# A change to a kernel

A Trainium2 kernel in raw Bass. Each change is traced through the code before it is run; then its result is given, and at the end why.

## The inputs

From the reference program:

~~~python
kernel_name = 'mk_gnn_resnorm_d1_gnn_r8_dae6a2'
_drawn_inputs = setup_inputs
def setup_inputs(seed: int=0):
    np.random.seed(seed)
    _w = jnp.asarray
    def _rec_inputs():
        import jax
        import jax.numpy as jnp
        _gk = jax.random.key(seed)
        x = -0.0005121 + 1.001 * jax.random.normal(jax.random.fold_in(_gk, 1), (6250, 64), jnp.float32)
        _s = jax.random.randint(jax.random.fold_in(_gk, 2), (100000,), 0, 6250, jnp.int32)
        _d = jax.random.randint(jax.random.fold_in(_gk, 3), (100000,), 0, 6250, jnp.int32)
        _loop = jnp.arange(6250, dtype=jnp.int32)
        src = jnp.concatenate([_s, _d, _loop])
        dst = jnp.concatenate([_d, _s, _loop])
        _o = jnp.argsort(dst, stable=True)
        src = src[_o]
        dst = dst[_o]
        return (x, src, dst)
    x, src, dst = _rec_inputs()
    def _L0_gnn_setup():
        import jax, jax.numpy as jnp
        import numpy as np
        N = 6250
        E = 100000
        IN_NF = 64
        HID = 128
        OUT_NF = 64
        L = 4
        EH = HID // 2
        C = 1.0
        def _w(k, shape):
            return jax.random.normal(k, shape, dtype=jnp.float32) / np.sqrt(shape[-2]).astype(np.float32)
        key = jax.random.key(seed)
        ks = jax.random.split(key, 10)
        h = jax.random.normal(ks[0], (N, IN_NF), dtype=jnp.float32)
        edges = jax.random.randint(ks[1], (2, E), 0, N, dtype=jnp.int32)
        return {'h': h, 'edges': edges, 'W_in': _w(ks[2], (IN_NF, HID)), 'b_in': jnp.zeros((HID,), jnp.float32), 'eW1': _w(ks[3], (L, 2 * HID, EH)), 'eb1': jnp.zeros((L, EH), jnp.float32), 'eW2': _w(ks[4], (L, EH, EH)), 'eb2': jnp.zeros((L, EH), jnp.float32), 'nW1': _w(ks[5], (L, HID + EH, HID)), 'nb1': jnp.zeros((L, HID), jnp.float32), 'nW2': _w(ks[6], (L, HID, HID)), 'nb2': jnp.zeros((L, HID), jnp.float32), 'W_out': _w(ks[7], (HID, OUT_NF)), 'b_out': jnp.zeros((OUT_NF,), jnp.float32)}
    _L0_gnn_all = _L0_gnn_setup()
    _L0_gnn_in = {k: v for k, v in _L0_gnn_all.items() if k in ('W_in', 'b_in', 'eW1', 'eb1', 'eW2', 'eb2', 'nW1', 'nb1', 'nW2', 'nb2', 'W_out', 'b_out')}
    del _L0_gnn_all
    return {'x': x, 'src': src, 'dst': dst, 'L0_gnn_W_in': _L0_gnn_in['W_in'], 'L0_gnn_b_in': _L0_gnn_in['b_in'], 'L0_gnn_eW1': _L0_gnn_in['eW1'], 'L0_gnn_eb1': _L0_gnn_in['eb1'], 'L0_gnn_eW2': _L0_gnn_in['eW2'], 'L0_gnn_eb2': _L0_gnn_in['eb2'], 'L0_gnn_nW1': _L0_gnn_in['nW1'], 'L0_gnn_nb1': _L0_gnn_in['nb1'], 'L0_gnn_nW2': _L0_gnn_in['nW2'], 'L0_gnn_nb2': _L0_gnn_in['nb2'], 'L0_gnn_W_out': _L0_gnn_in['W_out'], 'L0_gnn_b_out': _L0_gnn_in['b_out']}
def setup_inputs(seed=0):
    import zlib
    import numpy as np
    out = dict(_drawn_inputs(seed))
    spreads = {'L0_gnn_b_in': (0.0, 0.1),
     'L0_gnn_eb1': (0.0, 0.1),
     'L0_gnn_eb2': (0.0, 0.1),
     'L0_gnn_nb1': (0.0, 0.634),
     'L0_gnn_nb2': (0.0, 0.465),
     'L0_gnn_b_out': (0.0, 0.8)}
    factors = {}
    for name, (base, spread) in spreads.items():
        noise = np.random.default_rng([zlib.crc32(name.encode()), seed]).standard_normal(out[name].shape)
        drawn = base * np.exp(spread * noise) if base else spread * noise
        out[name] = jnp.asarray(drawn.astype(out[name].dtype))
    for name, factor in factors.items():
        out[name] = (out[name] * factor).astype(out[name].dtype)
    return out
~~~

## The kernel

This version passes the check below. Parts that the changes do not touch are left out, as marked.

~~~python
import concourse.bass as bass
from concourse import mybir
from contextlib import ExitStack
F32 = mybir.dt.float32
BF16 = mybir.dt.bfloat16
I32 = mybir.dt.int32
ALU = mybir.AluOpType
ACT = mybir.ActivationFunctionType
AX = mybir.AxisListType
DVE_ONLY = [mybir.EngineType.DVE]
ACT_ONLY = [mybir.EngineType.Activation]
P = 128
TPQ = 8
PPQ = TPQ // 2
DMA = 16
ROUND = 12582912.0
def done(n):
    return n + 1
def divisor(n, most, even_count=False):
    return max(d for d in range(1, most + 1) if n % d == 0 and not (even_count and (n // d) % 2))
def build_gnn(nc, x, src, dst, W_in, b_in, eW1, eb1, eW2, eb2, nW1, nb1, nW2, nb2, W_out, b_out, out):
    N, F = x.shape
    E = src.shape[0]
    H = W_in.shape[1]
    L, _, EH = eW1.shape
    assert H == P and EH * 2 == P and F == EH
    NT = divisor(N, P)
    NB = N // NT
    GT = divisor(NB, 5, even_count=True)
    NG = NB // GT
    NI = NB // 2
    NC = -(-E // P)
    CTAIL = E - (P - 1) * NC
    assert 0 < CTAIL <= NC and NC - CTAIL <= P
    SB = divisor(NC, 16, even_count=True)
    NBAT = NC // SB
    GPB = -(-SB // 2)
    CB = divisor(NC, P)
    MEAN = E / NB ** 2
    BT = -(-int((MEAN + MEAN ** 0.5) * NB) // P)
    BT += BT % 2
    C = BT * P // NB
    FASTT = NB * BT
    UNITS = [(u, min(TPQ, BT - u)) for u in range(0, BT, TPQ)]
    NU = len(UNITS)
    NQ = -(-((E + NB * (P - 1)) // P) // TPQ)
    NQ += NQ % 2
    T = NQ * TPQ
    TT = FASTT + 1 + T
    RBF, RBG = divisor(FASTT, P), divisor(T, P)
# ... lines 51 to 63 left out
    records = nc.dram_tensor("records", (P * TT, 2), I32).ap()
    cell_rows = nc.dram_tensor("cell_rows", (NC, P), F32).ap()
    dtile_rows = nc.dram_tensor("dtile_rows", (NC, P), BF16).ap()
    src_rows_d = nc.dram_tensor("src_rows_d", (FASTT, P), BF16).ap()
    dst_rows_d = nc.dram_tensor("dst_rows_d", (FASTT, P), BF16).ap()
    gen_rows_d = nc.dram_tensor("gen_rows_d", (T, P), BF16).ap()
    dst_table = nc.dram_tensor("dst_table", (N, EH), F32).ap()
    with ExitStack() as ctx:
        def sb(name, shape, dt, c=ctx):
            return c.enter_context(nc.sbuf_tensor(name, shape, dt))
        def sem(name, n=0):
            if n:
                return [ctx.enter_context(nc.semaphore(f"{name}{k}")) for k in range(n)]
            return ctx.enter_context(nc.semaphore(name))
# ... lines 78 to 106 left out
        g_dst = sb("g_dst", [P, T], I32)
        tile_bucket = sb("tile_bucket", [P, T], I32)
        trips = sb("trips", [P, 1], I32)
        with ExitStack() as early:
            tri = sb("tri", [P, P], F32, early)
            ones = sb("ones", [P, P], F32, early)
            before = sb("before", [P, 2, 2 * P], F32, early)
# ... lines 114 to 151 left out
            first = sb("first", [P, NB], F32, early)
            trips_i = sb("trips_i", [P, 2], I32, early)
            PADT = 512
# ... lines 155 to 166 left out
        agg = sb("agg", [P, NB, EH], F32)
# ... lines 168 to 178 left out
        idx_stage = sb("idx_stage", [P, 2, TPQ], I32)
        gath = sb("gath", [P, 2, TPQ * EH], F32)
        s1 = sb("s1", [P, 2, PPQ * P], F32)
        msg = sb("msg", [P, 2, TPQ, EH], F32)
        msg_r1 = sb("msg_r1", [P, 2, TPQ, EH], F32)
        msg3 = sb("msg3", [P, 2, TPQ, 3, EH], BF16)
        u_sb = sb("u_sb", [H, 2, NT], F32)
        stat = sb("stat", [P, 4, NB], F32)
        psum = ctx.enter_context(nc.psum_tensor("psum", [P, 8, 512], F32))
        def bank2(k):
            return psum[:, k:k + 2, :].rearrange("p b c -> p (b c)")
# ... lines 190 to 200 left out
        turn = sem("turn")
# ... lines 202 to 215 left out
        batch_done = sem("batch_done", 2)
        looked = sem("looked")
        grouped = sem("grouped")
        count_set = sem("count_set")
        look_read = sem("look_read")
        rk = sem("rk")
# ... lines 222 to 225 left out
        tile_step = sem("tile_step")
        weights, b2_step, b1_zero = sem("weights"), sem("b2_step"), sem("b1_zero")
        tab_ps, tab_sum, tab_hi, tab_r, tab_mid, tab_done = (sem(n) for n in
            ("tab_ps", "tab_sum", "tab_hi", "tab_r", "tab_mid", "tab_done"))
        table_out = sem("table_out", 2)
        ids_in, pick_ready, pick_t_ready = sem("ids_in", 2), sem("pick_ready", 2), sem("pick_t_ready", 2)
        rows_ready, pre_ready, s1_ready, z_ready = (sem(n, 2) for n in ("rows_ready", "pre_ready", "s1_ready", "z_ready"))
        hi_ready, msg3_ready, agg_ready = sem("hi_ready", 2), sem("msg3_ready", 2), sem("agg_ready", 2)
        msg_set = sem("msg_set")
        bucket_out = sem("bucket_out", 2)
        split_step = sem("split_step")
        g_ids_in, g_pick_ready, g_pick_t_ready = sem("g_ids_in", 2), sem("g_pick_ready", 2), sem("g_pick_t_ready", 2)
        g_rows_ready, g_idx_ready, gathered = sem("g_rows_ready", 2), sem("g_idx_ready", 2), sem("gathered", 2)
        g_pre_ready, g_s1_ready, g_z_ready = (sem(n, 2) for n in ("g_pre_ready", "g_s1_ready", "g_z_ready"))
        g_msg_ready, g_agg_ready, g_added = (sem(n, 2) for n in ("g_msg_ready", "g_agg_ready", "g_added"))
# ... lines 241 to 244 left out
        N_WEIGHTS = 11
        N_CONSTS = 7
        SU = NI * NU
        block = ctx.enter_context(nc.Block())
        def unit(i, n):
            return (i, n) if n >= 0 else (i - 1, n + 2 * NU)
        def over_units(eng, step, lag):
            for n in range(2 * NU):
                step(0, n, first=True)
            if NI > 1:
                with eng.Fori(1, NI) as i:
                    for n in range(2 * NU):
                        step(i, n)
            for n in range(lag):
                step(NI, n, last=True)
        @block.sync
        def _(sp):
            x_v = x.rearrange("(i p) f -> p i f", p=NT)
            sp.dma_start(x_sb[0:NT, :, :], x_v).then_inc(loaded, DMA)
            sp.dma_start(W_in_sb[:, :], W_in).then_inc(loaded, DMA)
            sp.dma_start(b_in_sb[:, :], b_in.rearrange("(h o) -> h o", o=1)).then_inc(loaded, DMA)
            sp.dma_start(W_out_sb[:, :], W_out).then_inc(loaded, DMA)
# ... lines 267 to 277 left out
            with sp.Fori(0, NBAT // 2) as j:
                for s in range(2):
                    at = bass.ds((2 * j + s) * SB, SB)
                    sp.wait_ge(batch_done[s], done(j))
                    sp.dma_start(cell_bc[:, s, :], cell_rows[at, :].rearrange("t p -> (t p)").partition_broadcast(P)).then_inc(bc_in[s], DMA)
                    sp.dma_start(dtile_bc[:, s, :], dtile_rows[at, :].rearrange("t p -> (t p)").partition_broadcast(NB)).then_inc(bc_in[s], DMA)
# ... lines 284 to 298 left out
            with sp.Fori(0, L) as l:
# ... lines 300 to 311 left out
                def ids(i, n, first=False, last=False):
                    b, (u, tiles) = n // NU, UNITS[n % NU]
                    s, cnt = n % 2, l * SU + i * NU + n // 2
                    sp.wait_ge(pick_ready[s], done(2 * cnt))
                    for k, d in enumerate((src_rows_d, dst_rows_d)):
                        sp.dma_start(ids_bc[:, s, k, 0:tiles * P],
                                     d[bass.ds((2 * i + b) * BT + u, tiles), :].rearrange("t p -> (t p)")
                                     .partition_broadcast(P)).then_inc(ids_in[s], DMA)
# ... lines 320 to 331 left out
                for s in range(2):
                    sp.wait_ge(pick_ready[s], done(2 * (l + 1) * SU))
                    sp.sem_inc(turn, 1)
                with sp.Fori(0, n_trips) as j:
                    for s in range(2):
                        it = l * n_trips + j
                        sp.wait_ge(g_pick_ready[s], done(it))
                        sp.dma_start(ids_bc[:, s, 0, :], gen_rows_d[bass.ds((2 * j + s) * TPQ, TPQ), :]
                                     .rearrange("t p -> (t p)").partition_broadcast(P)).then_inc(g_ids_in[s], DMA)
                for s in range(2):
                    sp.wait_ge(g_pick_ready[s], done((l + 1) * n_trips))
                    sp.sem_inc(turn, 1)
            sp.wait_ge(h_ready, (L + 1) * NB)
            sp.dma_start(x_fin[0:NT, :, :], x_v).then_inc(x_back, DMA)
            sp.wait_ge(o_ready, 1)
            sp.dma_start(out.rearrange("(i p) f -> p i f", p=NT), y[0:NT, :, :]).then_inc(stored, DMA)
            sp.wait_ge(stored, DMA)
        @block.gpsimd
        def _(pool):
            G = nc.gpsimd
            for to, pattern, b0, mult in ((lane, [[1, P]], 0, 0), (part, [[1, 1]], 0, 1), (tile_i, [[1, NB]], 0, 0),
                                          (col_no, [[1, NC]], P - NC, 0), (tile_no, [[1, T]], 0, 0)):
                G.iota(to[:, :], pattern, base=b0, channel_multiplier=mult,
                       allow_small_or_imprecise_dtypes=True).then_inc(consts, 1)
            G.memset(src_raw[:, :], N).then_inc(consts, 1)
            G.memset(dst_raw[:, :], 0).then_inc(consts, 1)
            G.memset(pads[:, :, 0], -1).then_inc(pad_set, 1)
            G.memset(pads[:, :, 1], 0).then_inc(pad_set, 1)
            pool.wait_ge(padded, DMA * -(-TT // PADT))
            with pool.Fori(0, NBAT // 2) as j:
                for s in range(2):
                    pool.wait_ge(staged[s], 3 * (j + 1))
                    pool.sem_inc(turn, 1)
                    for c in range(SB):
                        G.indirect_dma_start(
                            out=records, out_offset=bass.IndirectOffsetOnAxis(ap=pos_stage[:, s, c:c + 1], axis=0),
                            in_=rec_stage[:, s, c, :], in_offset=None).then_inc(scattered[s], DMA)
            pool.wait_ge(sorted_, 4)
            more = pool.value_load(trips[0:1, 0:1], min_val=1, max_val=NQ // 2 - 1)
            n_trips = more + 1
            with pool.Fori(0, L) as l:
                with pool.Fori(0, n_trips) as j:
                    for s in range(2):
                        pool.wait_ge(g_idx_ready[s], l * n_trips + j + 1)
                        pool.sem_inc(turn, 1)
                        for t in range(TPQ):
                            G.indirect_dma_start(
                                out=gath[:, s, t * EH:(t + 1) * EH], out_offset=None, in_=dst_table,
                                in_offset=bass.IndirectOffsetOnAxis(ap=idx_stage[:, s, t:t + 1], axis=0),
                            ).then_inc(gathered[s], DMA)
        @block.vector
        def _(v):
            V = nc.vector
            for s_ in (*pick_ready, *g_pick_ready, *g_added, *bucket_out, *batch_done, rk, tile_step, look_read, count_set, split_step):
                v.sem_inc(s_, done(0))
            n_seq = [0]
            def step(ins):
                n_seq[0] += 1
                ins.then_inc(seq, 1)
                v.wait_ge(seq, n_seq[0])
            def bc(ap, shape, *dims):
                for d in dims:
                    ap = ap.unsqueeze(d)
                return ap.to_broadcast(shape)
            v.wait_ge(consts, N_CONSTS)
            step(V.tensor_scalar(ident[:, :], lane[:, :], part[:, 0:1], None, ALU.is_equal))
            step(V.tensor_copy(ident_b[:, :], ident[:, :]))
            step(V.tensor_scalar(tri[:, :], lane[:, :], part[:, 0:1], None, ALU.is_gt))
            step(V.memset(ones[:, :], 1.0))
            step(V.memset(ones_b[:, :], 1.0))
# ... lines 402 to 410 left out
            def tile_of(to, f, tmp, size=NT):
                step(V.tensor_scalar(tmp, f, 1.0 / size, -(size - 1) / (2.0 * size), ALU.mult, ALU.add))
                step(V.tensor_scalar(to, tmp, ROUND, -ROUND, ALU.add, ALU.add))
# ... lines 414 to 428 left out
            def one_hots(s, at, sems):
                for oh, t in ((oh_dt, dtile), (oh_st, stile)):
                    V.tensor_tensor(oh[:, s, :, :], bc(tile_i[:, :], [P, SB, NB], 1),
                                    bc(t[:, at], [P, SB, NB], 2), ALU.is_equal).then_inc(sems[s], 1)
# ... lines 433 to 458 left out
            RK = GPB + 6
            def batch(j, s, first_time=False):
                n_rk = (2 * j + s) * RK
                at = bass.ds((2 * j + s) * SB, SB)
                one_hots(s, at, oh_ready)
                v.wait_ge(bc_in[s], 2 * DMA * (j + 1))
                V.tensor_scalar(oh_d[:, s, :], dtile_bc[:, s, :], part[0:NB, 0:1], None,
                                ALU.is_equal).then_inc(oh_ready[s], 1)
                for g in range(GPB):
                    c0 = 2 * g
                    k = min(2, SB - c0)
                    gs = (s * GPB + g) % 2
                    n = (2 * j + s) * GPB + g
                    v.wait_ge(grouped, n + 1)
                    v.wait_ge(count_set, done(n))
                    V.tensor_tensor(look[:, 1 - gs, 0, :], look[:, gs, 0, :], group_ps[gs], ALU.add).then_inc(count_set, 1)
                    for m in range(k):
                        V.scalar_tensor_tensor(eq[:, m, 0:(m + 1) * P], cell_bc[:, s, c0 * P:(c0 + m + 1) * P],
                                               cell[:, bass.ds((2 * j + s) * SB + c0 + m, 1)], before[:, m, 0:(m + 1) * P],
                                               ALU.is_equal, ALU.mult, accum_out=r_in[:, s, c0 + m:c0 + m + 1])
                    v.wait_ge(looked, n + 1)
                    V.tensor_tensor(prod[:, gs, 0:k, :, :],
                                    look_ps[:, gs, 0:k * 2 * NB].rearrange("p (c w i) -> p c w i", w=2, i=NB),
                                    bc(oh_st[:, s, c0:c0 + k, :], [P, k, 2, NB], 2), ALU.mult).then_inc(look_read, 1)
                    v.wait_ge(look_read, done(n + 1))
                    V.reduce_sum(r_cell[:, s, c0:c0 + k, :], prod[:, gs, 0:k, :, :], AX.X).then_inc(rk, 1)
                v.wait_ge(rk, done(n_rk + GPB))
                base_at = r_cell[:, s, 0:SB, 1]
                V.tensor_tensor(f_d[:, :], base[:, at], base_at, ALU.subtract)
                V.tensor_tensor(f_r[:, :], r_cell[:, s, 0:SB, 0], r_in[:, s, :], ALU.add).then_inc(rk, 1)
                v.wait_ge(rk, done(n_rk + GPB + 1))
                V.scalar_tensor_tensor(f_t[:, :], f_r[:, :], float(C), f_d[:, :], ALU.is_lt, ALU.mult)
                V.tensor_tensor(f_u[:, :], f_r[:, :], base_at, ALU.add).then_inc(rk, 1)
                v.wait_ge(rk, done(n_rk + GPB + 2))
                V.tensor_tensor(f_lin[:, :], f_t[:, :], f_u[:, :], ALU.add).then_inc(rk, 1)
                v.wait_ge(rk, done(n_rk + GPB + 3))
                V.tensor_scalar(f_lo[:, :], f_lin[:, :], P - 1, None, ALU.bitwise_and).then_inc(rk, 1)
                V.tensor_scalar(f_hi[:, :], f_lin[:, :], 7, None, ALU.logical_shift_right).then_inc(rk, 1)
                v.wait_ge(rk, done(n_rk + GPB + 5))
                if not first_time:
                    v.wait_ge(scattered[s], DMA * SB * j)
                V.scalar_tensor_tensor(pos_stage[:, s, :], f_lo[:, :], float(TT), f_hi[:, :],
                                       ALU.mult, ALU.add).then_inc(staged[s], 1)
                V.tensor_copy(f_d[:, 0:1], f_d[:, 0:1]).then_inc(rk, 1)
                v.wait_ge(rk, done(n_rk + RK))
                v.sem_inc(batch_done[s], 1)
# ... lines 505 to 513 left out
            def transposed(k, r, n):
                v.wait_ge(t_done, k)
                if k > 3:
                    v.wait_ge(t_out, DMA * (k - 3))
                V.tensor_copy(rows_t[0:r, 0:n * P], t_ps[0:r, 0:n * P]).then_inc(t_copied, 1)
# ... lines 519 to 535 left out
            with v.Fori(0, L) as l:
                v.wait_ge(weights, DMA * N_WEIGHTS * (l + 1))
                B2 = 8
                def b2(k, ins):
                    ins.then_inc(b2_step, 1)
                    v.wait_ge(b2_step, l * B2 + k)
# ... lines 542 to 549 left out
                for g in range(NG + 2):
# ... lines 551 to 558 left out
                    if 1 <= g <= NG:
# ... lines 560 to 563 left out
                        V.tensor_tensor(tab_r1[0:NT, s, :, :], tab_f[0:NT, s, :, :], table[0:NT, at, 0, :],
                                        ALU.subtract).then_inc(tab_r, 1)
                    if g >= 2:
                        s, n, at = g % 2, l * NG + g - 2, slice((g - 2) * GT, (g - 1) * GT)
                        v.wait_ge(tab_mid, n + 1)
                        V.tensor_tensor(table[0:NT, at, 2, :], tab_r1[0:NT, s, :, :], table[0:NT, at, 1, :],
                                        ALU.subtract).then_inc(tab_done, 1)
                def cells(i, n, first=False, last=False):
                    if not last:
                        b, (u, tiles) = n // NU, UNITS[n % NU]
                        s, cnt = n % 2, l * SU + i * NU + n // 2
                        v.wait_ge(ids_in[s], 2 * DMA * (cnt + 1))
                        v.wait_ge(pre_ready[s], done(cnt))
                        for k in range(2):
                            V.tensor_scalar(pick[:, s, k, 0:tiles * P], ids_bc[:, s, k, 0:tiles * P], part[:, 0:1], None,
                                            ALU.is_equal).then_inc(pick_ready[s], 1)
                    if not (first and n < 2) and not (last and n > 1):
                        i2, n2 = unit(i, n - 2)
                        tiles, s, cnt = UNITS[n2 % NU][1], n2 % 2, l * SU + i2 * NU + n2 // 2
                        m2 = 2 * (l * 2 * SU + i2 * 2 * NU + n2)
                        v.wait_ge(hi_ready[s], cnt + 1)
                        V.tensor_tensor(msg_r1[:, s, 0:tiles, :], msg[:, s, 0:tiles, :], msg3[:, s, 0:tiles, 0, :],
                                        ALU.subtract).then_inc(split_step, 1)
                        v.wait_ge(split_step, done(m2 + 1))
                        V.tensor_copy(msg3[:, s, 0:tiles, 1, :], msg_r1[:, s, 0:tiles, :]).then_inc(split_step, 1)
                    if not (first and n < 1) and not (last and n > 0):
                        i1, n1 = unit(i, n - 1)
                        b, (u, tiles) = n1 // NU, UNITS[n1 % NU]
                        s, cnt = n1 % 2, l * SU + i1 * NU + n1 // 2
                        v.wait_ge(agg_ready[s], done(cnt))
                        V.tensor_tensor(pick_t[:, s, 0:tiles, :], bc(lane[:, :], [P, tiles, P], 1),
                                        bc(recv[:, bass.ds((2 * i1 + b) * BT + u, tiles)], [P, tiles, P], 2),
                                        ALU.is_equal).then_inc(pick_t_ready[s], 1)
                    if not (first and n < 2) and not (last and n > 1):
                        i2, n2 = unit(i, n - 2)
                        tiles, s = UNITS[n2 % NU][1], n2 % 2
                        v.wait_ge(split_step, done(m2 + 2))
                        V.tensor_tensor(msg3[:, s, 0:tiles, 2, :], msg_r1[:, s, 0:tiles, :], msg3[:, s, 0:tiles, 1, :],
                                        ALU.subtract).then_inc(msg3_ready[s], 1)
                    if not (first and n < 3) and not (last and n > 2):
                        i3, n3 = unit(i, n - 3)
                        if n3 % NU == NU - 1:
                            b = n3 // NU
                            cnt3 = l * SU + i3 * NU + n3 // 2
                            v.wait_ge(agg_ready[n3 % 2], done(cnt3 + 1))
                            V.reduce_sum(agg[:, bass.ds(2 * i3 + b, 1), :].rearrange("p o e -> p (o e)"),
                                         agg_ps[:, b, 0:3 * EH].rearrange("p (k e) -> p e k", e=EH),
                                         AX.X).then_inc(bucket_out[b], 1)
                over_units(v, cells, 3)
                more = v.value_load(trips[0:1, 0:1], min_val=1, max_val=NQ // 2 - 1)
                n_trips = more + 1
                v.wait_ge(bucket_out[0], done((l + 1) * NI))
                v.wait_ge(bucket_out[1], done((l + 1) * NI))
                def prepare(q, it, s):
                    v.wait_ge(g_ids_in[s], DMA * (it + 1))
                    v.wait_ge(g_pre_ready[s], done(it))
                    V.tensor_scalar(pick[:, s, 0, :], ids_bc[:, s, 0, :], part[:, 0:1], None,
                                    ALU.is_equal).then_inc(g_pick_ready[s], 1)
                    v.wait_ge(g_agg_ready[s], done(it))
                    V.tensor_tensor(pick_g[:, s, :, :], bc(lane[:, :], [P, TPQ, P], 1),
                                    bc(g_recv[:, bass.ds(q * TPQ, TPQ)], [P, TPQ, P], 2),
                                    ALU.is_equal).then_inc(g_pick_t_ready[s], 1)
                def add(q, it, s):
                    _, bucket = nc.values_load_multi_w_load_instructions(
                        tile_bucket[0:1, bass.ds(q * TPQ, TPQ)], engines=DVE_ONLY, min_val=0, max_val=NB - 1,
                        skip_runtime_bounds_check_because="a count of buckets that end before is 0 to NB - 1")
                    v.wait_ge(g_agg_ready[s], done(it + 1))
                    for k in range(TPQ):
                        if k:
                            v.wait_ge(g_added[s], done(it * TPQ + k))
                        else:
                            v.wait_ge(g_added[1 - s], done((it + s) * TPQ))
                        where = agg[:, bass.ds(bucket[k], 1), :].rearrange("p o e -> p (o e)")
                        V.tensor_tensor(where, where, agg_ps[:, s, k * EH:(k + 1) * EH], ALU.add).then_inc(g_added[s], 1)
# ... lines 638 to 666 left out
            Y, SQ, ST = y[0:NT, :, :], sq[0:NT, :, :], stat[0:NT, :, :]
# ... lines 668 to 678 left out
        def _(act):
            A = nc.scalar
# ... lines 681 to 686 left out
            for g in range(NG):
# ... lines 688 to 694 left out
                A.activation(hT[:, g * GT * NT:(g + 1) * GT * NT].rearrange("h (i c) -> h i c", c=NT),
                             grp_ps[s][:, 0:GT * P].rearrange("h (i c) -> h i c", c=P)[:, :, 0:NT],
                             ACT.Identity, bias=b_in_sb[:, 0:1]).then_inc(h_ready, GT)
            def batch(j, s, first_time=False):
                if not first_time:
                    act.wait_ge(scattered[s], DMA * SB * j)
                at = bass.ds((2 * j + s) * SB, SB)
                A.copy(rec_stage[:, s, :, 0], src_raw[:, at]).then_inc(staged[s], 1)
                A.copy(rec_stage[:, s, :, 1], dst_raw[:, at]).then_inc(staged[s], 1)
            act.wait_ge(look_ready, 1)
            for s in range(2):
                batch(0, s, first_time=True)
            with act.Fori(1, NBAT // 2) as j:
                for s in range(2):
                    batch(j, s)
            act.wait_ge(sorted_, 4)
            with act.Fori(0, L) as l:
                for g in range(NG + 1):
                    if g < NG:
                        act.wait_ge(tab_sum, l * NG + g + 1)
                        A.copy(table[0:NT, g * GT:(g + 1) * GT, 0, :], tab_f[0:NT, g % 2, :, :]).then_inc(tab_hi, 1)
                    if g:
                        act.wait_ge(tab_r, l * NG + g)
                        A.copy(table[0:NT, (g - 1) * GT:g * GT, 1, :], tab_r1[0:NT, (g - 1) % 2, :, :]).then_inc(tab_mid, 1)
                act.wait_ge(tab_done, (l + 1) * NG)
                def bucket_rows(i, b):
                    A.copy(rows[0:NT, b, :, :], table[0:NT, bass.ds(2 * i + b, 1), :, 0:EH]
                           .rearrange("p o k e -> p (o k) e")).then_inc(rows_ready[b], 1)
                def cells(i, n, first=False, last=False):
                    if not last:
                        s, cnt = n % 2, l * SU + i * NU + n // 2
                        tiles = UNITS[n % NU][1]
                        act.wait_ge(pre_ready[s], done(cnt + 1))
                        act.wait_ge(z_ready[s], done(cnt))
                        A.activation(s1[:, s, 0:tiles // 2 * P], pre_ps[:, s, 0:tiles // 2 * P],
                                     ACT.Silu).then_inc(s1_ready[s], 1)
                        if n % NU == NU - 1:
                            bucket_rows(i + 1, n // NU)
                    if not (first and n < 1) and not (last and n > 0):
                        i1, n1 = unit(i, n - 1)
                        tiles, s, cnt = UNITS[n1 % NU][1], n1 % 2, l * SU + i1 * NU + n1 // 2
                        act.wait_ge(z_ready[s], done(cnt + 1))
                        act.wait_ge(agg_ready[s], done(cnt))
                        A.activation(msg[:, s, 0:tiles, :].rearrange("p t e -> p (t e)"), z_ps[:, s, 0:tiles * EH],
                                     ACT.Silu).then_inc(msg_set, 1)
                        m1 = l * 2 * SU + i1 * 2 * NU + n1
                        act.wait_ge(msg_set, m1 + 1)
                        A.copy(msg3[:, s, 0:tiles, 0, :], msg[:, s, 0:tiles, :]).then_inc(hi_ready[s], 1)
                for b in range(2):
                    bucket_rows(0, b)
                over_units(act, cells, 1)
                more = act.value_load(trips[0:1, 0:1], min_val=1, max_val=NQ // 2 - 1)
                n_trips = more + 1
                def stage_indices(q, it, s):
                    act.wait_ge(g_pre_ready[s], done(it))
                    A.copy(idx_stage[:, s, :], g_dst[:, bass.ds(q * TPQ, TPQ)]).then_inc(g_idx_ready[s], 1)
                def stage_rows(q, it, s):
                    _, bucket = nc.values_load_multi_w_load_instructions(
                        tile_bucket[0:1, bass.ds(q * TPQ, TPQ)], engines=ACT_ONLY, min_val=0, max_val=NB - 1,
                        skip_runtime_bounds_check_because="a count of buckets that end before is 0 to NB - 1")
                    for k in range(TPQ):
                        A.copy(rows_g[0:NT, s, k, :, :],
                               table[0:NT, bass.ds(bucket[k], 1), :, 0:EH].rearrange("p o k e -> p (o k) e"),
                               ).then_inc(g_rows_ready[s], 1)
                def silus(it, s, ahead=None):
                    act.wait_ge(g_pre_ready[s], done(it + 1))
                    act.wait_ge(g_z_ready[s], done(it))
                    A.activation(s1[:, s, :], pre_ps[:, s, :], ACT.Silu).then_inc(g_s1_ready[s], 1)
                    if ahead is not None:
                        stage_indices(ahead, it + 1, s)
                    act.wait_ge(g_z_ready[s], done(it + 1))
                    act.wait_ge(g_agg_ready[s], done(it))
                    A.activation(msg[:, s, :, :].rearrange("p t e -> p (t e)"), z_ps[:, s, :],
                                 ACT.Silu).then_inc(g_msg_ready[s], 1)
                    if ahead is not None:
                        stage_rows(ahead, it + 1, s)
                for s in range(2):
                    act.wait_ge(table_out[s], DMA * (NG // 2) * (l + 1))
                    stage_indices(s, l * n_trips, s)
                    stage_rows(s, l * n_trips, s)
                for s in range(2):
                    act.wait_ge(agg_ready[s], done((l + 1) * SU))
                with act.Fori(0, more) as j:
                    for s in range(2):
                        silus(l * n_trips + j, s, ahead=2 * j + 2 + s)
# ... lines 780 to 790 left out
        def _(pe):
            def mm(o, a, b, start=True, stop=True):
                return nc.tensor.matmul(o, a, b, start=start, stop=stop)
# ... lines 794 to 810 left out
            def transpose(k, a, r, n, i):
                pe.wait_ge(t_ready, k)
                if k > 1:
                    pe.wait_ge(t_copied, k - 1)
                for m in range(n):
                    last = mm(t_ps[0:r, m * P:(m + 1) * P], a[:, m * r:(m + 1) * r], i[:, :])
                last.then_inc(t_done, 1)
# ... lines 818 to 822 left out
            Z = zeros_b[:, 0:NB]
# ... lines 824 to 857 left out
            with pe.Fori(0, L) as l:
# ... lines 859 to 869 left out
                def before_silu(i, n):
                    b, (u, tiles) = n // NU, UNITS[n % NU]
                    s, cnt, half = n % 2, l * SU + i * NU + n // 2, tiles // 2 * P
                    pe.wait_ge(s1_ready[s], done(cnt))
                    pe.wait_ge(pick_ready[s], done(2 * (cnt + 1)))
                    pe.wait_ge(rows_ready[b], l * (NI + 1) + i + 1)
                    at = pieces(tiles, u)
                    ends = {h: max(k for k, p in enumerate(at) if p[0] == h) for h in range(2)
                            if any(p[0] == h for p in at)}
                    for k in range(3):
                        for h in range(2):
                            mm(pre_ps[h * EH:(h + 1) * EH, s, 0:half], rows[0:NT, b, k, :],
                               pick[0:NT, s, 0, h * half:(h + 1) * half], start=k == 0, stop=k == 2 and h not in ends)
                    for m, (h, c0, w, d) in enumerate(at):
                        for k in range(3):
                            last = mm(pre_ps[h * EH:(h + 1) * EH, s, c0:c0 + w], table[0:NT, d, k, EH:P],
                                      pick[0:NT, s, 1, h * half + c0:h * half + c0 + w],
                                      start=False, stop=k == 2 and m == ends[h])
                    last.then_inc(pre_ready[s], 1)
                def second(i, n):
                    tiles, s, cnt = UNITS[n % NU][1], n % 2, l * SU + i * NU + n // 2
                    pe.wait_ge(s1_ready[s], done(cnt + 1))
                    mm(z_ps[:, s, 0:tiles * EH], ones_b[:, :],
                       b2_parts[:, 0:tiles, :].rearrange("p t e -> p (t e)"), stop=False)
                    for k in range(tiles // 2):
                        last = mm(z_ps[:, s, k * P:(k + 1) * P], s1[:, s, k * P:(k + 1) * P], w2_sb[:, :],
                                  start=False, stop=k == tiles // 2 - 1)
                    last.then_inc(z_ready[s], 1)
                def sums(i, n):
                    b, (u, tiles) = n // NU, UNITS[n % NU]
                    s, cnt = n % 2, l * SU + i * NU + n // 2
                    pe.wait_ge(pick_t_ready[s], cnt + 1)
                    pe.wait_ge(msg3_ready[s], cnt + 1)
                    if u == 0:
                        pe.wait_ge(bucket_out[b], done(l * NI + i))
                    for m in range(tiles):
                        t = m // 2 + (m % 2) * (tiles // 2)
                        last = mm(agg_ps[:, b, 0:3 * EH], pick_t[:, s, t, :],
                                  msg3[:, s, m, :, :].rearrange("p k e -> p (k e)"),
                                  start=u + m == 0, stop=u + m == BT - 1)
                    last.then_inc(agg_ready[s], 1)
                def cells(i, n, first=False, last=False):
                    if not last:
                        before_silu(i, n)
                    if not (first and n < 1) and not (last and n > 0):
                        second(*unit(i, n - 1))
                    if not (first and n < 2):
                        sums(*unit(i, n - 2))
                over_units(pe, cells, 2)
                more = pe.value_load(trips[0:1, 0:1], min_val=1, max_val=NQ // 2 - 1)
                n_trips = more + 1
                for s in range(2):
                    pe.wait_ge(s1_ready[s], done((l + 1) * SU))
                    pe.wait_ge(hi_ready[s], (l + 1) * SU)
                    pe.wait_ge(bucket_out[s], done((l + 1) * NI))
                pe.sem_inc(turn, 1)
                with pe.Fori(0, n_trips) as j:
                    for s in range(2):
                        it = l * n_trips + j
                        pe.wait_ge(gathered[s], DMA * TPQ * (it + 1))
                        pe.wait_ge(g_s1_ready[s], done(it))
                        for k in range(PPQ):
                            mm(pre_ps[:, s, k * P:(k + 1) * P], gath[:, s, k * P:(k + 1) * P], ident[:, :],
                               start=k == 0, stop=False)
                        pe.wait_ge(g_pick_ready[s], done(it + 1))
                        pe.wait_ge(g_rows_ready[s], TPQ * (it + 1))
                        for k in range(PPQ):
                            for p3 in range(3):
                                for h in range(2):
                                    t = 2 * k + h
                                    last = mm(pre_ps[h * EH:(h + 1) * EH, s, k * P:(k + 1) * P],
                                              rows_g[0:NT, s, t, p3, :], pick[0:NT, s, 0, t * P:(t + 1) * P],
                                              start=False, stop=k == PPQ - 1 and p3 == 2)
                        last.then_inc(g_pre_ready[s], 1)
                        pe.wait_ge(g_msg_ready[s], done(it))
                        mm(z_ps[:, s, :], ones_b[:, :], b2_parts[:, :, :].rearrange("p t e -> p (t e)"), stop=False)
# ... lines 946 to 984 left out
_INS = ['x', 'src', 'dst'] + ['L0_gnn_' + n for n in
                              ('W_in', 'b_in', 'eW1', 'eb1', 'eW2', 'eb2', 'nW1', 'nb1', 'nW2', 'nb2', 'W_out', 'b_out')]
def kernel(**inputs):
# ... lines 988 to 993 left out
    for name in _INS:
        a = _np.ascontiguousarray(inputs[name])
        arrays[f"in_{name}_dram"] = a
        args.append(nc.dram_tensor(f"in_{name}_dram", a.shape, _mybir.dt.from_np(a.dtype), kind="ExternalInput").ap())
    shape = tuple(arrays["in_x_dram"].shape)
    args.append(nc.dram_tensor("out_dram", shape, _mybir.dt.float32, kind="ExternalOutput").ap())
# ... lines 1000 to 1003 left out
~~~

## The check

Each version is built for the chip and then run in the instruction-level simulator with its race detector on. The run must end, and the outputs must be finite and agree with the reference within bounds. A version can fail by a data race, a semaphore race, a deadlock, NaN or inf, wrong values, a read of memory that it has not written, or a refusal by the build. The simulator fills memory that was never written with NaN and refuses most reads of bytes that still belong to an earlier tile. The race detector takes semaphore waits and drains, with what follows from them, as order. Queue order serves between TensorE's matmuls and transposes, except in the row-tile case below; on another engine it does not order a compute instruction's write after an earlier compute instruction's read, whatever the distance. It also counts as data races, when nothing orders them, two engines on one PSUM bank and 32-partition quadrant, reads included; two matmuls from different row tiles of one tiling mode into one bank and quadrant; and two Pool instructions in which different Q7 cores both read or both write the same 16 partitions, the cores being counted from each operand's start partition. A wait on an engine's compute instruction covers its earlier compute instructions. Most reads of SBUF or PSUM bytes last written under another tensor's name are refused, padding included.

## Change 1, to the kernel above

~~~diff
--- before.py
+++ after.py
@@ -257,6 +257,10 @@
                         step(i, n)
             for n in range(lag):
                 step(NI, n, last=True)
+        def bc(ap, shape, *dims):
+            for d in dims:
+                ap = ap.unsqueeze(d)
+            return ap.to_broadcast(shape)
         @block.sync
         def _(sp):
             x_v = x.rearrange("(i p) f -> p i f", p=NT)
@@ -349,6 +353,7 @@
         @block.gpsimd
         def _(pool):
             G = nc.gpsimd
+            pool.sem_inc(split_step, done(0))
             for to, pattern, b0, mult in ((lane, [[1, P]], 0, 0), (part, [[1, 1]], 0, 1), (tile_i, [[1, NB]], 0, 0),
                                           (col_no, [[1, NC]], P - NC, 0), (tile_no, [[1, T]], 0, 0)):
                 G.iota(to[:, :], pattern, base=b0, channel_multiplier=mult,
@@ -370,29 +375,41 @@
             more = pool.value_load(trips[0:1, 0:1], min_val=1, max_val=NQ // 2 - 1)
             n_trips = more + 1
             with pool.Fori(0, L) as l:
-                with pool.Fori(0, n_trips) as j:
+                def gather(it, s):
+                    pool.wait_ge(g_idx_ready[s], it + 1)
+                    pool.sem_inc(turn, 1)
+                    for t in range(TPQ):
+                        G.indirect_dma_start(
+                            out=gath[:, s, t * EH:(t + 1) * EH], out_offset=None, in_=dst_table,
+                            in_offset=bass.IndirectOffsetOnAxis(ap=idx_stage[:, s, t:t + 1], axis=0),
+                        ).then_inc(gathered[s], DMA)
+                def cells(i, n, first=False):
+                    tiles, s, cnt = UNITS[n % NU][1], n % 2, l * SU + i * NU + n // 2
+                    m = 2 * (l * 2 * SU + i * 2 * NU + n)
+                    pool.wait_ge(hi_ready[s], cnt + 1)
+                    G.tensor_tensor(msg_r1[:, s, 0:tiles, :], msg[:, s, 0:tiles, :], msg3[:, s, 0:tiles, 0, :],
+                                    ALU.subtract).then_inc(split_step, 1)
+                    pool.wait_ge(split_step, done(m + 1))
+                    G.tensor_copy(msg3[:, s, 0:tiles, 1, :], msg_r1[:, s, 0:tiles, :]).then_inc(split_step, 1)
+                    pool.wait_ge(split_step, done(m + 2))
+                    G.tensor_tensor(msg3[:, s, 0:tiles, 2, :], msg_r1[:, s, 0:tiles, :], msg3[:, s, 0:tiles, 1, :],
+                                    ALU.subtract).then_inc(msg3_ready[s], 1)
+                for s in range(2):
+                    gather(l * n_trips, s)
+                over_units(pool, cells, 0)
+                with pool.Fori(1, n_trips) as j:
                     for s in range(2):
-                        pool.wait_ge(g_idx_ready[s], l * n_trips + j + 1)
-                        pool.sem_inc(turn, 1)
-                        for t in range(TPQ):
-                            G.indirect_dma_start(
-                                out=gath[:, s, t * EH:(t + 1) * EH], out_offset=None, in_=dst_table,
-                                in_offset=bass.IndirectOffsetOnAxis(ap=idx_stage[:, s, t:t + 1], axis=0),
-                            ).then_inc(gathered[s], DMA)
+                        gather(l * n_trips + j, s)
         @block.vector
         def _(v):
             V = nc.vector
-            for s_ in (*pick_ready, *g_pick_ready, *g_added, *bucket_out, *batch_done, rk, tile_step, look_read, count_set, split_step):
+            for s_ in (*pick_ready, *g_pick_ready, *g_added, *bucket_out, *batch_done, rk, tile_step, look_read, count_set):
                 v.sem_inc(s_, done(0))
             n_seq = [0]
             def step(ins):
                 n_seq[0] += 1
                 ins.then_inc(seq, 1)
                 v.wait_ge(seq, n_seq[0])
-            def bc(ap, shape, *dims):
-                for d in dims:
-                    ap = ap.unsqueeze(d)
-                return ap.to_broadcast(shape)
             v.wait_ge(consts, N_CONSTS)
             step(V.tensor_scalar(ident[:, :], lane[:, :], part[:, 0:1], None, ALU.is_equal))
             step(V.tensor_copy(ident_b[:, :], ident[:, :]))
@@ -577,15 +594,6 @@
                         for k in range(2):
                             V.tensor_scalar(pick[:, s, k, 0:tiles * P], ids_bc[:, s, k, 0:tiles * P], part[:, 0:1], None,
                                             ALU.is_equal).then_inc(pick_ready[s], 1)
-                    if not (first and n < 2) and not (last and n > 1):
-                        i2, n2 = unit(i, n - 2)
-                        tiles, s, cnt = UNITS[n2 % NU][1], n2 % 2, l * SU + i2 * NU + n2 // 2
-                        m2 = 2 * (l * 2 * SU + i2 * 2 * NU + n2)
-                        v.wait_ge(hi_ready[s], cnt + 1)
-                        V.tensor_tensor(msg_r1[:, s, 0:tiles, :], msg[:, s, 0:tiles, :], msg3[:, s, 0:tiles, 0, :],
-                                        ALU.subtract).then_inc(split_step, 1)
-                        v.wait_ge(split_step, done(m2 + 1))
-                        V.tensor_copy(msg3[:, s, 0:tiles, 1, :], msg_r1[:, s, 0:tiles, :]).then_inc(split_step, 1)
                     if not (first and n < 1) and not (last and n > 0):
                         i1, n1 = unit(i, n - 1)
                         b, (u, tiles) = n1 // NU, UNITS[n1 % NU]
@@ -594,22 +602,16 @@
                         V.tensor_tensor(pick_t[:, s, 0:tiles, :], bc(lane[:, :], [P, tiles, P], 1),
                                         bc(recv[:, bass.ds((2 * i1 + b) * BT + u, tiles)], [P, tiles, P], 2),
                                         ALU.is_equal).then_inc(pick_t_ready[s], 1)
-                    if not (first and n < 2) and not (last and n > 1):
-                        i2, n2 = unit(i, n - 2)
-                        tiles, s = UNITS[n2 % NU][1], n2 % 2
-                        v.wait_ge(split_step, done(m2 + 2))
-                        V.tensor_tensor(msg3[:, s, 0:tiles, 2, :], msg_r1[:, s, 0:tiles, :], msg3[:, s, 0:tiles, 1, :],
-                                        ALU.subtract).then_inc(msg3_ready[s], 1)
-                    if not (first and n < 3) and not (last and n > 2):
-                        i3, n3 = unit(i, n - 3)
-                        if n3 % NU == NU - 1:
-                            b = n3 // NU
-                            cnt3 = l * SU + i3 * NU + n3 // 2
-                            v.wait_ge(agg_ready[n3 % 2], done(cnt3 + 1))
-                            V.reduce_sum(agg[:, bass.ds(2 * i3 + b, 1), :].rearrange("p o e -> p (o e)"),
+                    if not (first and n < 4) and not (last and n > 3):
+                        i4, n4 = unit(i, n - 4)
+                        if n4 % NU == NU - 1:
+                            b = n4 // NU
+                            cnt = l * SU + i4 * NU + n4 // 2
+                            v.wait_ge(agg_ready[n4 % 2], done(cnt + 1))
+                            V.reduce_sum(agg[:, bass.ds(2 * i4 + b, 1), :].rearrange("p o e -> p (o e)"),
                                          agg_ps[:, b, 0:3 * EH].rearrange("p (k e) -> p e k", e=EH),
                                          AX.X).then_inc(bucket_out[b], 1)
-                over_units(v, cells, 3)
+                over_units(v, cells, 4)
                 more = v.value_load(trips[0:1, 0:1], min_val=1, max_val=NQ // 2 - 1)
                 n_trips = more + 1
                 v.wait_ge(bucket_out[0], done((l + 1) * NI))
@@ -708,6 +710,8 @@
                 for s in range(2):
                     batch(j, s)
             act.wait_ge(sorted_, 4)
+            more = act.value_load(trips[0:1, 0:1], min_val=1, max_val=NQ // 2 - 1)
+            n_trips = more + 1
             with act.Fori(0, L) as l:
                 for g in range(NG + 1):
                     if g < NG:
@@ -716,6 +720,12 @@
                     if g:
                         act.wait_ge(tab_r, l * NG + g)
                         A.copy(table[0:NT, (g - 1) * GT:g * GT, 1, :], tab_r1[0:NT, (g - 1) % 2, :, :]).then_inc(tab_mid, 1)
+                def stage_indices(q, it, s):
+                    act.wait_ge(g_pre_ready[s], done(it))
+                    A.copy(idx_stage[:, s, :], g_dst[:, bass.ds(q * TPQ, TPQ)]).then_inc(g_idx_ready[s], 1)
+                for s in range(2):
+                    act.wait_ge(table_out[s], DMA * (NG // 2) * (l + 1))
+                    stage_indices(s, l * n_trips, s)
                 act.wait_ge(tab_done, (l + 1) * NG)
                 def bucket_rows(i, b):
                     A.copy(rows[0:NT, b, :, :], table[0:NT, bass.ds(2 * i + b, 1), :, 0:EH]
@@ -743,11 +753,6 @@
                 for b in range(2):
                     bucket_rows(0, b)
                 over_units(act, cells, 1)
-                more = act.value_load(trips[0:1, 0:1], min_val=1, max_val=NQ // 2 - 1)
-                n_trips = more + 1
-                def stage_indices(q, it, s):
-                    act.wait_ge(g_pre_ready[s], done(it))
-                    A.copy(idx_stage[:, s, :], g_dst[:, bass.ds(q * TPQ, TPQ)]).then_inc(g_idx_ready[s], 1)
                 def stage_rows(q, it, s):
                     _, bucket = nc.values_load_multi_w_load_instructions(
                         tile_bucket[0:1, bass.ds(q * TPQ, TPQ)], engines=ACT_ONLY, min_val=0, max_val=NB - 1,
@@ -769,8 +774,6 @@
                     if ahead is not None:
                         stage_rows(ahead, it + 1, s)
                 for s in range(2):
-                    act.wait_ge(table_out[s], DMA * (NG // 2) * (l + 1))
-                    stage_indices(s, l * n_trips, s)
                     stage_rows(s, l * n_trips, s)
                 for s in range(2):
                     act.wait_ge(agg_ready[s], done((l + 1) * SU))
@@ -911,16 +914,15 @@
                 def cells(i, n, first=False, last=False):
                     if not last:
                         before_silu(i, n)
+                    if not (first and n < 3):
+                        sums(*unit(i, n - 3))
                     if not (first and n < 1) and not (last and n > 0):
                         second(*unit(i, n - 1))
-                    if not (first and n < 2):
-                        sums(*unit(i, n - 2))
-                over_units(pe, cells, 2)
+                over_units(pe, cells, 3)
                 more = pe.value_load(trips[0:1, 0:1], min_val=1, max_val=NQ // 2 - 1)
                 n_trips = more + 1
                 for s in range(2):
                     pe.wait_ge(s1_ready[s], done((l + 1) * SU))
-                    pe.wait_ge(hi_ready[s], (l + 1) * SU)
                     pe.wait_ge(bucket_out[s], done((l + 1) * NI))
                 pe.sem_inc(turn, 1)
                 with pe.Fori(0, n_trips) as j:
~~~

### Trace

1. The diff, hunk by hunk.
- `bc` moves from the vector block to the outer scope.
- Pool now gives `split_step` its initial `done(0)`. Vector drops that increment.
- Pool gets `gather(it, s)` and `cells`. The order is two trip-0 gathers, then the split of every unit (`msg`, `msg_r1`, `msg3`), then `Fori(1, n_trips)` for the other gathers.
- Vector loses both split parts, and its bucket reduce goes from lag 3 to lag 4.
- ACT loads `trips` before the layer loop. It runs `stage_indices` for trip 0 after the table copies, before the fast units. `stage_rows` stays late.
- PE runs `sums` at lag 3, ahead of `second`, and drops its `hi_ready` wait.

2. Sizes. N=6250 gives NT=125, NB=50, GT=5, NG=10, NI=25. E=206250, so MEAN=82.5 and BT=36. UNITS are four of 8 tiles and one of 4, so NU=5, there are 10 units per `i`, and SU=125. The parity of n survives `unit` because it adds 10.

3. Split counts on Pool. At the first unit m=0 and `split_step` is 1. The subtract makes it 2 = `done(1)`, and the copy makes it 3 = `done(2)`. At l=0, i=1, n=0, m=20: the sum before is 21, and the waits are for 22 and 23. The last unit of layer 0 has m=498, with waits 500 and 501; layer 1 begins with m=500 and waits for 502. The counts agree. Each read of `msg_r1` and of `msg3[...,1,:]` has its completion wait, which the Trainium skill requires where one Pool instruction reads what another core wrote. All operands are in SBUF and start at partition 0, so PSUM is not touched and the cores match.

4. Can Pool overwrite `msg_r1[s]` or `msg3[s]` too early? It waits for `hi_ready[s] >= cnt+1`. ACT issues that copy after `agg_ready[s] >= done(cnt)`, whose `sums` waited for `msg3_ready[s]`, the last Pool operation on that slot. The chain closes both, and `msg` as well.

5. PE order. At step n it runs `before_silu(n)`, `sums(n-3)`, `second(n-1)`. ACT's unit n-1 needs `z_ready` from `second(n-1)` and `agg_ready` from `sums(n-3)`. `sums(n-3)` needs `hi_ready` of n-3, made in ACT step n-2 from `second(n-3)` at PE step n-2, and `pick_t` from Vector step n-2. Vector step n issues `pick(n)` first, then waits for `sums(n-3)`. There is no cycle. The tail n=0,1,2 sums units 7, 8, 9, and `second` runs unit 9 at n=0.

6. Bucket reduce. Unit 4 is reduced at Vector step 8, and unit 9 at step 3 of the next `i` or of the tail (four tail steps, n=3). PE needs `bucket_out[0]` at step 3 of the next `i` and `bucket_out[1]` at step 8, so both come in time. No group restarts before its reduce, because `u == 0` still waits.

7. Does the dropped `hi_ready` wait leave `z_ps` open? PE waited for `msg3_ready` of all units in `sums`. Pool's last operation followed `hi_ready`, and ACT's copy followed its `z_ps` read. That closes it.

8. `n_trips` on ACT: `trips` is read after `sorted_ >= 4`, as on Pool. `g_dst` is read after ACT waits on Vector's `tab_sum`. The writer of `g_dst` and the end of life of the early tensors under `idx_stage` and `gath` are in omitted lines; no finding rests on them.

9. Reuse of `idx_stage` and `gath`: `stage_indices` waits for `g_pre_ready[s] >= done(it)`, and PE made that after `gathered[s]` and after its reads of `gath`. At l=1, it=n_trips, which is the last trip of layer 0. This closes.

10. What orders the early gather after the writes of `dst_table`? ACT runs, for each s: `act.wait_ge(table_out[s], DMA * (NG // 2) * (l + 1))`, then `stage_indices(s, l * n_trips, s)`. At l=0, s=0 it waits for `table_out[0] >= 80`, five writes of one slot. Then `g_idx_ready[0]` rises. Pool wakes on `g_idx_ready[s] >= it + 1` alone and issues eight gathers with `in_=dst_table`, the whole table. The other five writes count on `table_out[1]`, which ACT waits for only in the next turn of its loop.

11. Is slot 1 ordered by another path? The writes of `dst_table` are issued in omitted lines. NG=10 and `NG // 2` per semaphore fit alternating groups. ACT's earlier waits, `tab_sum` and `tab_r`, come from Vector. Reuse of a `tab_f` slot could tie in group 7's write, but group 9's write follows the sum of group 9, and nothing later reuses its slot in this layer. ACT has not yet reached `tab_done`, and Pool waits on nothing else. The Trainium skill says that DMAs are not ordered by queue or engine. So the write of group 9 (625 of the 6250 rows) and the gathers of slot 0 look unordered.

12. Why was the old place different? The same per-slot waits stood after `over_units(act, cells, 1)`. By then ACT had followed 250 units through PE, Vector and the ids that SP loads. An SP wait on both table semaphores before the ids would reach ACT by that path. Such an SP wait would be in omitted lines, so it is a possibility, not a fact. The new place is ahead of every unit, so any such order is lost. The slot 1 gathers follow both waits and are safe.

13. Weighing. The split, lags, PSUM reuse and counts close. The remaining fault is the slot 0 gather, which can read table rows while the last slot 1 write is in flight, with no wait between them. The detector should report this before any wrong value appears. The reservation is the unseen issue of the table writes. The forecast is a data race on `dst_table` in the first layer.

Verdict before the run: it fails with a data race (chance of passing: 30 in 100).

### Result

The version failed with a data race.

~~~text
RaceCondition: Single-core race (core 0)
READ(dst_table) without proper synchronization with prior op WRITE(dst_table) that updates table_out1 to 80, but this READ only waited on table_out1 >= 64. Both are SDMA packets (numbered per (queue, engine) ring, over the whole run, in the order their producers registered them): prior is packets on HWDGE queue of SP (qSPDynamicHW) engines 0,1,2,3,4 (#291 on engine 0); current is packet #1614 on SWDGE queue 0 (qPoolDynamic) engine 10: different DMA queues, and nothing but a waited semaphore orders packets across queues. Remedy: wait the earlier DMA's semaphore before issuing the later one.
Prior Instruction I-230 :  SP DMACopy wait:S[tab_sum]>=R[SP_tmp_227] out=[dt.float32@dst_table_set+360000:[[64, 125], [8000, 5], [1, 64]]] in=[dt.float32@tab_f_set+704:[[1280, 125], [128, 5], [1, 64]]] queue=qSPDynamicHW mode=Copy oob_is_err=True cce_op=AluOpType.bypass single_packet=False ant_dge_precooked=True  update:S[table_out1]+=16
Current Instruction I-611 :  PL DMACopy out=[dt.float32@gath_set+128:[[1024, 128], [1, 64]]] in=[dt.float32@dst_table_set:[[64, 6250], [1, 64]], dt.int32@idx_stage_set+2:[[16, 128], [1, 1]], R[Pool_last_index_609]] queue=qPoolDynamic mode=Copy oob_is_err=True cce_op=AluOpType.bypass single_packet=False ant_dge_precooked=False  update:S[gathered0]+=16
~~~

## Trying a fix

Steps 10 and 11 found it. I-230 writes elements from 360000 = 45 * 125 * 64, group 9, bringing `table_out1` to 80; gather I-611 (`gathered0`, t=2) follows only 64, four writes. Both semaphores must reach their totals before the first `stage_indices`.

~~~diff
--- before.py
+++ after.py
@@ -726,4 +726,5 @@
                 for s in range(2):
                     act.wait_ge(table_out[s], DMA * (NG // 2) * (l + 1))
+                for s in range(2):
                     stage_indices(s, l * n_trips, s)
                 act.wait_ge(tab_done, (l + 1) * NG)
~~~

Both totals are now waited for before either index copy, so `g_idx_ready` carries all ten table writes to Pool in every layer. No count or space changes. The writes need `tab_sum`, for which ACT has already waited, and not `tab_mid`, as far as I-230 shows, so a deadlock is unlikely. The remaining risk is a second fault: the unseen early tensors under `idx_stage` and `gath`, or the lagged `sums`. The printed chains there close. Chance of passing: 85 in 100.

The patched version passed the check.

The run confirms that the added loop closes the race and that the simulator finds no other fault in the moved splits, the early gathers or the lags; the patched version was not run on a chip. The patch cures the fault. It gives up the overlap of slot 0's index copy with the last writes counted on `table_out[1]`. Pool could instead wait for both semaphores before its first `gather` of a layer; that was not tried.

## Why change 1 failed

The rule is stated by the message and by the DMA page of the Trainium skill: between DMAs on different queues, as here, only a waited completion semaphore orders one after the other. Before the change the per-slot waits stood after `over_units(act, cells, 1)`. A chip has the same hazard, since a gather could fetch rows not yet landed; not run.

The trace in hindsight. The forecast was right. Steps 10 and 11 decided it, and they hold: the first names the early release, the second the write left uncovered. Step 11 also allowed that slot reuse could tie in group 7's write, which the 64 in the message bears out. Steps 11 and 12 rested partly on left-out lines, namely the issue of the table writes and the earlier protection. The result settles the doubt about the writes: SP issues them, and group 9 counts on `table_out1`. The earlier protection stays unseen. No second fault was named, and the patched version keeps the moved splits and the new lags.

To carry over. When index staging that releases a gather is moved earlier, check that every write of the gathered table is ordered ahead of the first gather by a waited semaphore, on the gather's engine or on a path that it follows. A loop that waits on one semaphore and then releases covers only part of the table on its first turn.
